# A change to a kernel

A Trainium2 kernel in raw Bass. Each change is traced through the code before it is run; then its result is given, and at the end why.

## The inputs

From the reference program:

~~~python
kernel_name = 'mk_gnn_ffn_d1_gnn_r8_678a8a'
~~~

The reference program's inputs, by name, type and shape:

~~~text
x: float32 [6250, 256]
src: int32 [100000]
dst: int32 [100000]
L0_gnn_w_in: float32 [256, 256]
L0_gnn_b_in: float32 [256]
L0_gnn_ln1_g: float32 [2, 256]
L0_gnn_ln1_b: float32 [2, 256]
L0_gnn_ln2_g: float32 [2, 256]
L0_gnn_ln2_b: float32 [2, 256]
L0_gnn_wq: float32 [2, 256, 256]
L0_gnn_bq: float32 [2, 256]
L0_gnn_wk: float32 [2, 256, 256]
L0_gnn_bk: float32 [2, 256]
L0_gnn_wv: float32 [2, 256, 256]
L0_gnn_bv: float32 [2, 256]
L0_gnn_wo: float32 [2, 256, 256]
L0_gnn_bo: float32 [2, 256]
L0_gnn_w1: float32 [2, 256, 1024]
L0_gnn_b1: float32 [2, 1024]
L0_gnn_w2: float32 [2, 1024, 256]
L0_gnn_b2: float32 [2, 256]
L0_ffn_attention_mask: float32 [8, 1, 1, 512]
L0_ffn_wr: float32 [256, 1]
L0_ffn_br: float32 [1]
L0_ffn_w1: float32 [256, 1024]
L0_ffn_b1: float32 [1024]
L0_ffn_w2: float32 [1024, 256]
L0_ffn_b2: float32 [256]
~~~

## The kernel

This version passes the check below. Parts that the changes do not touch are left out, as marked.

~~~python
from contextlib import ExitStack
import concourse.bass as bass
from concourse import mybir
ALU = mybir.AluOpType
ACT = mybir.ActivationFunctionType
AX = mybir.AxisListType
F32 = mybir.dt.float32
BF16 = mybir.dt.bfloat16
I32 = mybir.dt.int32
P = 128
N, D = 6250, 256
E = 100000
# ... lines 13 to 15 left out
EPS = 1e-5
# ... lines 17 to 22 left out
W = 2
# ... lines 24 to 30 left out
SC = -(-STEPS // P)
# ... lines 32 to 59 left out
class Progress:
# ... lines 61 to 72 left out
    def at(self, turn, step):
        lane, k, c = turn
        value = self.base[lane] + c * len(self.steps) + self.place[step]
        return value if k is None else k * len(self.steps) + value
    def wait(self, eng, turn, step, beside=None):
        if beside is not None:
            wait_beside(eng, beside, self.sems[turn[0]], self.at(turn, step))
        else:
            eng.wait_ge(self.sems[turn[0]], self.at(turn, step))
    def last_of(self, *steps):
        return max(steps, key=lambda s: self.place[s])
    def wait_turn(self, eng, turn, beside=None):
# ... lines 85 to 87 left out
        if beside is not None:
            wait_beside(eng, beside, self.sems[lane], value)
        else:
            eng.wait_ge(self.sems[lane], value)
    def tick(self, ins, turn, step):
        lane = turn[0]
        assert self.steps[self.told[lane] % len(self.steps)] == step, (step, self.steps[self.told[lane] % len(self.steps)])
        self.told[lane] += 1
        ins.then_inc(self.sems[lane], 1)
        return ins
# ... lines 98 to 104 left out
def plan_steps(nc, src, dst, dram, keep):
    with Phase(nc) as ctx:
        def sb(name, shape, dt=F32):
            return ctx.enter_context(nc.sbuf_tensor("plan_" + name, shape, dt))
        def ps(name, shape, dt=F32):
            return ctx.enter_context(nc.psum_tensor("plan_" + name, shape, dt))
        def sem(name):
            return ctx.semaphore("plan_" + name)
        padi = sb("padi", [1, 2, P], I32)
        frow_i = sb("frow_i", [1, TILES], I32)
        fblk_i = sb("fblk_i", [1, TILES], I32)
        trow_i = sb("trow_i", [1, TILES], I32)
# ... lines 117 to 122 left out
        step_i = sb("step_i", [P, SC], I32)
        step = sb("step", [P, SC])
        tile_ = sb("tile", [P, SC])
        tile_i = sb("tile_i", [P, SC], I32)
# ... lines 127 to 131 left out
        blk_i = sb("blk_i", [P, SC], I32)
        turn_i = sb("turn_i", [P, SC], I32)
        clip = sb("clip", [P, SC])
        regs_q = sb("regs_q", [P, SC], I32)
        regs_s = sb("regs_s", [P, SC], I32)
        regs_a = sb("regs_a", [P, SC, 4], I32)
        ends = sb("ends", [P, SC, 2])
        sg_i = sb("sg_i", [P, SC, P], I32)
        dg_i = sb("dg_i", [P, SC, P], I32)
# ... lines 141 to 151 left out
        tab_i = sb("tab_i", [P, SC * P], I32)
# ... lines 153 to 158 left out
        etmp = sb("etmp", [1, ETILES], I32)
        ekey = sb("ekey", [1, ETILES])
        etrow_i = sb("etrow_i", [1, ETILES], I32)
# ... lines 162 to 165 left out
        etile_i = sb("etile_i", [P, 1], I32)
        ebase = sb("ebase", [P, 1])
        eregs_f = sb("eregs_f", [P, 2])
        eregs_i = sb("eregs_i", [P, 2], I32)
# ... lines 170 to 192 left out
        def _(dve):
# ... lines 194 to 204 left out
            link(v.tensor_copy(step[:, :], step_i[:, :]))
# ... lines 206 to 213 left out
            for j in range(SC):
                link(v.tensor_scalar(cmp_[:, 1:TILES], keyb[:, 1:TILES], step[:, j:j + 1], 0.0,
                                     ALU.is_le, ALU.add, accum_out=tile_[:, j:j + 1]))
            link(v.tensor_copy(tile_i[:, :], tile_[:, :]), "tile")
            link(v.tensor_tensor(blk[:, :], step[:, :], tile_[:, :], ALU.subtract))
            link(v.tensor_scalar(base[:, :], blk[:, :], float(P), None, ALU.mult))
            link(v.tensor_scalar(clip[:, :], blk[:, :], float(BLOCKS - 1), None, ALU.min))
            link(v.tensor_scalar(regs_q[:, :], clip[:, :], float(D), None, ALU.mult))
            link(v.tensor_scalar(regs_a[:, :, 1], clip[:, :], float(QC), None, ALU.mult))
            link(v.memset(regs_a[:, :, 3], 0))
            for ahead, place in ((0, regs_s[:, :]), (SUMS - 1, regs_a[:, :, 0]), (SUMS - 2, regs_a[:, :, 2])):
                link(v.tensor_scalar(blk_i[:, :], clip[:, :], float(ahead), None, ALU.add))
                link(v.tensor_single_scalar(turn_i[:, :], blk_i[:, :], SUMS - 1, op=ALU.bitwise_and))
                link(v.tensor_scalar(place, turn_i[:, :], float(BANKED), None, ALU.mult))
# ... lines 228 to 232 left out
            link(v.tensor_scalar(d[:, :], base[:, :], float(P - 1), None, ALU.add))
# ... lines 234 to 266 left out
            link(v.tensor_scalar(ecmp[:, 1:ETILES], ekeyb[:, 1:ETILES], step[:, 0:1], 0.0,
                                 ALU.is_le, ALU.add, accum_out=etile[:, :]))
            link(v.tensor_copy(etile_i[:, :], etile[:, :]), "etile")
            link(v.tensor_tensor(ebase[:, :], step[:, 0:1], etile[:, :], ALU.subtract))
            link(v.tensor_scalar(eregs_f[:, 0:1], etile[:, :], float(QC), None, ALU.mult))
            link(v.tensor_scalar(eregs_f[:, 1:2], ebase[:, :], float(BLOCKS - 1), float(QC), ALU.min, ALU.mult))
            link(v.tensor_scalar(eregs_f[:, 1:2], eregs_f[:, 1:2], float(QC), None, ALU.add))
            link(v.tensor_copy(eregs_i[:, :], eregs_f[:, :]))
            link(v.tensor_scalar(ebase[:, :], ebase[:, :], float(P), None, ALU.mult))
# ... lines 276 to 298 left out
        def _(sp):
# ... lines 300 to 312 left out
            with nc.allow_non_contiguous_dma(reason="one address of every step"):
# ... lines 314 to 352 left out
def constants(nc, keep):
    with Phase(nc) as ctx:
        s_a = ctx.semaphore("const_a")
        s_b = ctx.semaphore("const_b")
        iota_i = ctx.enter_context(nc.sbuf_tensor("iota_i", [P, P], I32))
        part_i = ctx.enter_context(nc.sbuf_tensor("part_i", [P, 1], I32))
# ... lines 359 to 393 left out
def edge_pass(nc, layer, dram, keep):
    with Phase(nc) as ctx:
        def sb(name, shape, dt=F32):
            return ctx.enter_context(nc.sbuf_tensor(f"edge{layer}_{name}", shape, dt))
        def ps(name, shape, dt=F32):
            return ctx.enter_context(nc.psum_tensor(f"edge{layer}_{name}", shape, dt))
        def sem(name):
            return ctx.semaphore(f"edge{layer}_{name}")
        acc, qc = keep["acc"], keep["qc"]
        kv = sb("kv", [P, LANES, G, ROW])
        idx = sb("idx", [P, 4, G], I32)
# ... lines 405 to 407 left out
        regs_q = sb("regs_q", [1, 4, G], I32)
        regs_s = sb("regs_s", [1, 4, G], I32)
        regs_a = sb("regs_a", [1, 4, 4 * G], I32)
# ... lines 411 to 432 left out
        dve_p = Progress(nc, ctx, f"edge{layer}_dve", 4)
# ... lines 434 to 471 left out
        def _(sp):
# ... lines 473 to 479 left out
            def load_rel(turn, wait=True):
                if wait:
                    dve_p.wait(sp, later(turn, -2), "spread", beside=s_clear)
# ... lines 483 to 485 left out
            def load_rest(turn, wait=True):
                if wait:
                    before = later(turn, -4)
                    dve_p.wait(sp, before, f"value{PAIRS - 1}", beside=s_clear)
                    act_p.wait(sp, before, "ends1", beside=s_clear)
# ... lines 491 to 500 left out
            def store_ends(turn):
                lane = turn[0]
                act_p.wait(sp, turn, "ends1", beside=s_clear)
# ... lines 504 to 507 left out
            def load_flags(turn, wait=True):
                if wait:
                    dve_p.wait(sp, later(turn, -2), "top", beside=s_clear)
# ... lines 511 to 544 left out
        def _(pool):
            def rows(turn, first=False):
                lane = turn[0]
                for j in range(G):
                    if j == 0:
                        wait_beside(pool, s_clear, *fill(s_idx, 4, turn))
                    if not first:
                        pe_p.wait(pool, later(turn, -LANES), f"ends{j // HALF}", beside=s_clear)
# ... lines 553 to 647 left out
        def _(pe):
# ... lines 649 to 674 left out
            def body(turn, begun=4, end=False):
                places = {}
                for what, m in WEAVE:
# ... lines 678 to 689 left out
                    elif what == "turn":
                        dve_p.wait(pe, turn, f"score{PAIRS - 1}", beside=s_clear)
# ... lines 692 to 694 left out
            def rest(turn, what, m, places, earliest=False):
                lane = turn[0] % 2
                if what == "top":
                    dve_p.wait(pe, turn, "top", beside=s_clear)
# ... lines 699 to 791 left out
def merge_ends(nc, layer, dram, keep):
    with Phase(nc) as ctx:
        def sb(name, shape, dt=F32):
            return ctx.enter_context(nc.sbuf_tensor(f"merge{layer}_{name}", shape, dt))
        def ps(name, shape, dt=F32):
            return ctx.enter_context(nc.psum_tensor(f"merge{layer}_{name}", shape, dt))
        def sem(name):
            return ctx.semaphore(f"merge{layer}_{name}")
# ... lines 800 to 808 left out
        eregs = sb("eregs", [1, 2, EPAD + P], I32)
# ... lines 810 to 820 left out
        dve_p = Progress(nc, ctx, f"merge{layer}_dvep", LANES)
# ... lines 822 to 897 left out
        @block.scalar
        def _(act):
            act.wait_ge(s_v, at["below"])
            nc.scalar.activation(up[:, :], m[:, :], ACT.Exp, scale=SCALE).then_inc(s_weight, 1)
        @block.tensor
        def _(pe):
            t = nc.tensor
            for i in range(len(CUTS) - 1):
                pe.wait_ge(s_rows[i], 16)
                for u in range(CUTS[i], CUTS[i + 1]):
                    cut = slice(u * P, (u + 1) * P)
                    t.transpose(pz[:, cut], rows[:, u * QC + D:u * QC + D + H], ident[:, :])
                    mm = t.transpose(px[:, cut], rows[:, u * QC + D + H:(u + 1) * QC], ident[:, :])
            mm.then_inc(s_turned, 1)
            pe.wait_ge(s_weight, 1)
            pe.wait_ge(s_v, at["closing"])
            for u in range(ETILES):
                cut = slice(u * P, (u + 1) * P)
                for i, row in enumerate((closing[:, cut], up[:, cut])):
                    mm = t.transpose(pw[:, (2 * u + i) * H:(2 * u + i + 1) * H], row, ident[0:H, 0:H])
            mm.then_inc(s_turned, 1)
            pe.wait_ge(s_v, at[f"cut{len(CUTS) - 2}"])
            pe.wait_ge(s_regs, 16)
            def body(turns):
                tiles = values_of(nc, "PE", eregs[0:1, 0, bass.ds(number(turns[0]) + EFIRST, len(turns))],
                                  (ETILES - 1) * QC)
                for turn, at_ in zip(turns, tiles):
                    lane = turn[0]
                    dve_p.wait(pe, turn, "one_hot")
                    pe_p.tick(t.matmul(pm[lane][:, 0:QC], one_hot[:, lane, :], rows[:, bass.ds(at_, QC)],
                                       start=True, stop=True), turn, "summed")
            pairs_of(pe, body)
RSQRT_GUESS = 0x5F3759DF
NEWTON = 3
BANK = 4
ROLES = {"next": 1, "new": 0, "old": -1, "older": -2}
WEAVES = {
    "first": (("older", "qkv"), ("new", "norm_in"), ("new", "project"), ("old", "project_in"),
              ("old", "norm_q"), ("older", "qkv_out")),
    "middle": (("new", "merge"), ("new", "turn_agg"), ("new", "h_b"), ("old", "h_b2"), ("older", "qkv"),
               ("older", "qkv_out"), ("new", "attend"),
               ("old", "ffn_2"), ("new", "attended"), ("new", "norm_ff"), ("new", "ffn_1"),
               ("old", "ffn_out"), ("old", "norm_q"), ("new", "ffn_1b")),
    "last": (("new", "merge"), ("new", "turn_agg"), ("new", "h_b"), ("old", "h_b2"), ("older", "out_1"),
             ("older", "gate"), ("older", "out_1b"), ("new", "attend"), ("old", "ffn_2"), ("new", "attended"),
             ("older", "out_2"), ("new", "norm_ff"), ("new", "ffn_1"), ("older", "y_out"), ("old", "ffn_out"),
             ("old", "norm_out"), ("new", "ffn_1b")),
}
class RoleProgress:
    def __init__(self, nc, ctx, name, weave, steps):
        self.of = {}
        for role in ROLES:
            mine = [s for which, stage in weave if which == role for s in steps.get(stage, ())]
            if mine:
                progress = Progress(nc, ctx, f"{name}_{role}", 2)
                progress.begin(mine)
                self.of.update({s: progress for s in mine})
    def wait(self, eng, turn, step, beside=None):
        self.of[step].wait(eng, turn, step, beside)
    def tick(self, ins, turn, step):
        return self.of[step].tick(ins, turn, step)
def node_pass(nc, kind, a, dram, keep):
    weave = WEAVES[kind]
    layer = 0 if kind != "last" else 1
    nxt = 0 if kind == "first" else 1
    with Phase(nc) as ctx:
        def sb(name, shape, dt=F32):
            return ctx.enter_context(nc.sbuf_tensor(f"{kind}_{name}", shape, dt))
        def ps(name, shape, dt=F32):
            return ctx.enter_context(nc.psum_tensor(f"{kind}_{name}", shape, dt))
        def sem(name):
            return ctx.semaphore(f"{kind}_{name}")
        acc, qc, ident, self_ = keep["acc"], keep["qc"], keep["ident"], keep["self"]
        x = sb("x", [P, 2, W, D])
        h = sb("h", [P, 2, W, D])
        xn = sb("xn", [P, 2, W, D])
        xt = sb("xt", [P, 2, 2 * W * P])
        st = sb("st", [P, 2, W, 6])
        mv = sb("mv", [P, 2, W, 2])
        var = sb("var", [P, 2, W])
        minus_half = sb("minus_half", [P, 2, W])
        half_bits = sb("half_bits", [P, 2, W], I32)
        yy = sb("yy", [P, 2, W])
        rs = sb("rs", [P, 2, W])
        tmp = sb("tmp", [P, 2, W, D])
        pt = [ps(f"pt{i}", [P, 2 * W * P]) for i in range(2)]
        pp = [ps(f"pp{i}", [P, W * D]) for i in range(2)]
        ph = [ps(f"ph{i}", [P, 1024]) for i in range(2)]
        loads = []
        def col_of(name, vec):
            n = vec.shape[0] // P
            t = sb(name, [P, n])
            loads.append((t[:, :], vec.rearrange("(c p) -> p c", p=P)))
            return t
        def row_of(name, vec, into=None):
            n = vec.shape[0]
            t = sb(name, [P, n]) if into is None else into
            loads.append((t[:, 0:n] if into is None else into, vec.partition_broadcast(P)))
            return t
        def mat_of(name, mat, into=None):
            c = mat.shape[0] // P
            t = sb(name, [P, c, mat.shape[1]])[:, :, :] if into is None else into
            loads.append((t, mat.rearrange("(c p) n -> p c n", p=P)))
            return t
        if kind == "first":
            w_in = mat_of("w_in", a["L0_gnn_w_in"])
            b_in = row_of("b_in", a["L0_gnn_b_in"])
        if kind != "last":
            w_qkv = sb("w_qkv", [P, 2, 3 * D])
            b_qkv = sb("b_qkv", [P, 3 * D])
            for i, n in enumerate("qkv"):
                mat_of("", a[f"L0_gnn_w{n}"][nxt], w_qkv[:, :, i * D:(i + 1) * D])
                row_of("", a[f"L0_gnn_b{n}"][nxt], b_qkv[:, i * D:(i + 1) * D])
            g1 = col_of("g1", a["L0_gnn_ln1_g"][nxt])
            b1n = col_of("b1n", a["L0_gnn_ln1_b"][nxt])
            kv_out = sb("kv_out", [P, 2, W, KV])
        if kind != "first":
            w_o = mat_of("w_o", a["L0_gnn_wo"][layer])
            b_o = row_of("b_o", a["L0_gnn_bo"][layer])
            w_1 = mat_of("w_1", a["L0_gnn_w1"][layer])
            b_1 = col_of("b_1", a["L0_gnn_b1"][layer])
            w_2 = mat_of("w_2", a["L0_gnn_w2"][layer])
            b_2 = row_of("b_2", a["L0_gnn_b2"][layer])
            g2 = col_of("g2", a["L0_gnn_ln2_g"][layer])
            b2n = col_of("b2n", a["L0_gnn_ln2_b"][layer])
            h_in = sb("h_in", [P, 2, W, D])
            v_in = sb("v_in", [P, 2, W, D])
            agg_x = sb("agg_x", [P, 2 * W * P])
            agg = sb("agg", [P, 2, W, D])
            zm = sb("zm", [P, NBLK, 2, H])
            mx = sb("mx", [P, NBLK, H])
            has = sb("has", [P, NBLK, H])
            ee = sb("ee", [P, NBLK, 2, H])
            hid = sb("hid", [P, 2, W * FF])
        if kind == "last":
            f_1 = mat_of("f_1", a["L0_ffn_w1"])
            f_b1 = col_of("f_b1", a["L0_ffn_b1"])
            f_2 = mat_of("f_2", a["L0_ffn_w2"])
            f_b2 = row_of("f_b2", a["L0_ffn_b2"])
            w_r = row_of("w_r", a["L0_ffn_wr"].rearrange("d o -> (d o)"))
            b_r = row_of("b_r", a["L0_ffn_br"])
            gate = sb("gate", [P, 2, W])
            scratch = sb("scratch", [P, W, D])
        s_weights = sem("weights")
        s_factors = sem("factors")
        s_exp = sem("exp")
        s_zero = sem("zero")
        s_blank = sem("blank")
        s_x = [sem(f"x{i}") for i in range(2)]
        s_h = [sem(f"h{i}") for i in range(2)]
        s_v = [sem(f"v{i}") for i in range(2)]
        s_hout = [sem(f"h_out{i}") for i in range(2)]
        s_kvout = [sem(f"kv_out{i}") for i in range(2)]
# ... lines 1051 to 1058 stand in the diff
            "h_b": ["h_b"], "h_b2": ["h_b2"] + (["h_x"] if kind == "last" else []),
            "merge": ["agg_scaled", "v_scaled", "merged"],
            "attended": ["attended"],
            "norm_ff": norm_steps("ff"),
            "ffn_out": ["ffn"], "norm_out": norm_steps("out"),
            "gate": ["weighed", "base", "gate0", "gate", "gate_kept"], "y_out": ["y_b", "y0", "y1"],
        }
        pe_steps = {
            "norm_in": ["in_t"], "project": ["in_p"], "norm_q": ["q_t"], "qkv": ["qkv0", "qkv1"],
            "turn_agg": ["agg_t"], "attend": ["attend"], "norm_ff": ["ff_t"],
            "ffn_1": ["ffn_1_0", "ffn_1_1"], "ffn_1b": ["ffn_1_2", "ffn_1_3"], "ffn_2": ["ffn_2"],
            "norm_out": ["out_t"], "out_1": ["out_1_0", "out_1_1"], "out_1b": ["out_1_2", "out_1_3"],
            "out_2": ["out_2"],
        }
        act_steps = {
            "norm_in": ["in_x"], "norm_q": ["q_x0", "q_x"],
            "turn_agg": ["agg_x"], "norm_ff": ["ff_x0", "ff_x"],
            "ffn_1": [f"gelu{i}" for i in range(BANK)], "ffn_1b": [f"gelu{i}" for i in range(BANK, FF // P)],
# ... lines 1077 to 1082 stand in the diff
        def later(turn, n):
            lane, k, c = turn
            b = 2 * c + lane + n
            return (b % 2, k, b // 2)
        def exists(turn):
            return turn[1] is not None or 0 <= 2 * turn[2] + turn[0] < TURNS
        def woven(do, turn):
            for role, stage in weave:
                if exists(later(turn, ROLES[role])):
                    do(later(turn, ROLES[role]), stage)
        def blocks_of(eng, do):
            for b in range(-1, 4):
                woven(do, later((0, None, 0), b))
            with eng.Fori(2, TURNS // 2) as k:
                for lane in range(2):
                    woven(do, (lane, k, 0))
            for b in range(TURNS - 1, TURNS + 2):
                woven(do, later((0, None, 0), b))
        def number(turn, scale=1):
            lane, k, c = turn
            b = (2 * c + lane) * scale
            return b if k is None else k * (2 * scale) + b
        def landed(eng, sems, turn, beside=None):
            lane, k, c = turn
            value = 16 * (c + 1) if k is None else k * 16 + 16 * (c + 1)
            if beside is None:
                eng.wait_ge(sems[lane], value)
            else:
                wait_beside(eng, beside, sems[lane], value)
        def stored_before(eng, sems, turn):
            lane, k, c = turn
            if k is not None or c > 0:
                eng.wait_ge(sems[lane], 16 * c if k is None else k * 16 + 16 * c)
        before_exp = 4
        block = ctx.enter_context(nc.Block())
        @block.sync
        def _(sp):
            def rows_of(table, turn, cut=slice(0, D)):
                return table[bass.ds(number(turn, W * P), W * P), cut].rearrange("(w p) d -> p w d", p=P)
            def load(turn, first=False, final=False):
                lane = turn[0]
                before = later(turn, -2)
                if kind != "middle":
                    if not first:
                        dve_p.wait(sp, before, "in_normed1" if kind == "first" else "h_x", beside=s_zero)
                    if final:
                        sp.dma_start(x[0:LAST, lane, 0, :], a["x"][(TURNS - 1) * W * P:N, :]).then_inc(s_x[lane], 16)
                    else:
                        sp.dma_start(x[:, lane, :, :], rows_of(a["x"], turn)).then_inc(s_x[lane], 16)
                if kind != "first":
                    if not first:
                        dve_p.wait(sp, before, "merged", beside=s_zero)
                        dve_p.wait(sp, before, "h_b", beside=s_zero)
                    sp.dma_start(h_in[:, lane, :, :], rows_of(dram["h"], turn)).then_inc(s_h[lane], 16)
                    sp.dma_start(v_in[:, lane, :, :], rows_of(dram["kv"], turn, slice(D, KV))).then_inc(s_v[lane], 16)
            def store_h(turn):
                lane = turn[0]
                dve_p.wait(sp, turn, "h" if kind == "first" else "ffn", beside=s_zero)
                sp.dma_start(rows_of(dram["h"], turn), h[:, lane, :, :]).then_inc(s_hout[lane], 16)
            def store_kv(turn):
                lane = turn[0]
                dve_p.wait(sp, turn, "kv1", beside=s_zero)
                sp.dma_start(rows_of(dram["kv"], turn, slice(0, KV)), kv_out[:, lane, :, :])\
                    .then_inc(s_kvout[lane], 16)
            def one(turn, b=None):
                if exists(later(turn, 1)):
                    load(later(turn, 1), first=b is not None and b < 1, final=b == TURNS - 2)
                if kind != "last":
                    if exists(later(turn, -1)):
                        store_h(later(turn, -1))
                    if exists(later(turn, -2)):
                        store_kv(later(turn, -2))
            sp.wait_ge(s_zero, 1)
            for b in range(-1, 4):
                one(later((0, None, 0), b), b)
            with sp.Fori(2, TURNS // 2 - 1) as k:
                for lane in range(2):
                    one((lane, k, 0))
            for b in range(TURNS - 3, TURNS + 2):
                one(later((0, None, 0), b), b)
            if kind != "last":
                for s in (s_hout, s_kvout):
                    landed(sp, s, (0, None, TURNS // 2))
                    landed(sp, s, (1, None, TURNS // 2 - 1))
        @block.gpsimd
        def _(pool):
# ... lines 1169 to 1174 stand in the diff
            def step(ins, turn, name):
                dve_p.tick(ins, turn, name)
                dve_p.wait(dve, turn, name)
            def norm(turn, rows, tag):
                i = turn[0]
                for w in range(W):
                    dve_p.tick(v.bn_stats(out=st[:, i, w, :], in_=rows[:, w, :]), turn, f"{tag}_stats{w}")
                dve_p.wait(dve, turn, f"{tag}_stats{W - 1}", beside=s_weights)
# ... lines 1183 to 1201 stand in the diff
                dve_p.wait(dve, turn, f"{tag}_normed{W - 1}")
            def heads(ap):
                return ap.rearrange("p w (h d) -> p w h d", h=H)
            def per_head(ap):
                return bc(ap.unsqueeze(3), [P, W, H, DH])
            def each(row):
                return bc(row.unsqueeze(1), [P, W, D])
            def do(turn, stage):
                i = turn[0]
                xi, hi, ti = x[:, i, :, :], h[:, i, :, :], tmp[:, i, :, :]
                prod = pp[i][:, :].rearrange("p (w d) -> p w d", w=W)
                if stage == "norm_in":
                    landed(dve, s_x, turn)
                    if exists(later(turn, -2)):
                        pe_p.wait(dve, later(turn, -2), "q_t")
                    norm(turn, xi, "in")
                elif stage == "project_in":
                    stored_before(dve, s_hout, turn)
                    pe_p.wait(dve, turn, "in_p")
                    step(v.tensor_tensor(hi, prod, each(b_in[:, :]), ALU.add), turn, "h")
                elif stage == "norm_q":
                    norm(turn, hi, "q")
                elif stage == "qkv_out":
                    stored_before(dve, s_kvout, turn)
                    q = qc[:, bass.ds(number(turn, W * D), W * D)].rearrange("p (w d) -> p w d", w=W)
                    for w in range(W):
                        pe_p.wait(dve, turn, f"qkv{w}")
                        dve_p.tick(v.tensor_tensor(kv_out[:, i, w, :], ph[w][:, D:3 * D], b_qkv[:, D:3 * D], ALU.add),
                                   turn, f"kv{w}")
                        dve_p.tick(v.tensor_tensor(q[:, w, :], ph[w][:, 0:D], b_qkv[:, 0:D], ALU.add), turn, f"q{w}")
                    dve_p.wait(dve, turn, f"q{W - 1}", beside=s_weights)
                    dve_p.tick(v.tensor_tensor(ti, q, kv_out[:, i, :, 0:D], ALU.mult), turn, "qk")
                    dve_p.wait(dve, turn, "qk", beside=s_weights)
                    step(v.tensor_reduce(self_[:, bass.ds(number(turn, W * H), W * H)]
                                         .rearrange("p (w h) -> p w h", w=W), heads(ti), AX.X, ALU.add), turn, "self")
                elif stage == "merge":
                    if exists(later(turn, -2)):
                        pe_p.wait(dve, later(turn, -2), "agg_t")
                    landed(dve, s_v, turn)
                    by = zm[:, :, :, :].rearrange("p b c h -> p (b c h)")[:, bass.ds(number(turn, 2 * W * H), 2 * W * H)]
                    by = by.rearrange("p (w c h) -> p w c h", w=W, c=2)
                    summed = acc[:, bass.ds(number(turn, W * QC) + QC, W * QC)].rearrange("p (w n) -> p w n", w=W)
                    dve_p.tick(v.tensor_tensor(heads(agg[:, i, :, :]), heads(summed[:, :, 0:D]),
                                               per_head(by[:, :, 0, :]), ALU.mult), turn, "agg_scaled")
                    step(v.tensor_tensor(heads(v_in[:, i, :, :]), heads(v_in[:, i, :, :]), per_head(by[:, :, 1, :]),
                                         ALU.mult), turn, "v_scaled")
                    step(v.tensor_tensor(agg[:, i, :, :], agg[:, i, :, :], v_in[:, i, :, :], ALU.add), turn, "merged")
                elif stage == "h_b":
                    landed(dve, s_h, turn)
                    if kind == "middle":
                        stored_before(dve, s_hout, turn)
                    dve_p.tick(v.tensor_tensor(hi, h_in[:, i, :, :], each(b_o[:, :]), ALU.add), turn, "h_b")
                elif stage == "h_b2":
                    step(v.tensor_tensor(hi, hi, each(b_2[:, :]), ALU.add), turn, "h_b2")
                    if kind == "last":
                        landed(dve, s_x, turn)
                        dve_p.tick(v.tensor_tensor(hi, hi, xi, ALU.add), turn, "h_x")
                elif stage == "attended":
                    dve_p.wait(dve, turn, "h_b")
                    pe_p.wait(dve, turn, "attend")
                    step(v.tensor_tensor(hi, hi, prod, ALU.add), turn, "attended")
                elif stage == "norm_ff":
                    norm(turn, hi, "ff")
                elif stage == "ffn_out":
                    pe_p.wait(dve, turn, "ffn_2")
                    if kind == "last":
                        dve_p.wait(dve, turn, "h_x")
                        step(v.tensor_tensor(ti, hi, prod, ALU.add), turn, "ffn")
                    else:
                        step(v.tensor_tensor(hi, hi, prod, ALU.add), turn, "ffn")
                elif stage == "norm_out":
                    norm(turn, ti, "out")
                elif stage == "gate":
                    dve_p.tick(v.tensor_tensor(scratch[:, :, :], xn[:, i, :, :], each(w_r[:, :]), ALU.mult), turn,
                               "weighed")
                    base = qc[:, bass.ds(number(turn, W * D), W * D)].rearrange("p (w d) -> p w d", w=W)
                    dve_p.tick(v.tensor_tensor(base, ti, xn[:, i, :, :], ALU.add), turn, "base")
                    dve_p.wait(dve, turn, "weighed")
                    step(v.tensor_reduce(gate[:, i, :], scratch[:, :, :], AX.X, ALU.add), turn, "gate0")
                    step(v.tensor_tensor(gate[:, i, :], gate[:, i, :], bc(b_r[:, :], [P, W]), ALU.add), turn, "gate")
                    dve_p.tick(v.tensor_copy(keep["gates"][:, bass.ds(number(turn, W), W)], gate[:, i, :]),
                               turn, "gate_kept")
                elif stage == "y_out":
                    pe_p.wait(dve, turn, "out_2")
                    step(v.tensor_tensor(scratch[:, :, :], prod, each(f_b2[:, :]), ALU.add), turn, "y_b")
# ... lines 1287 to 1312 left out
            if kind == "first":
                v.memset(acc[:, NBLK * QC:(NBLK + 1) * QC], 0.0).then_inc(s_blank, 1)
            v.memset(x[:, :, :, :], 0.0).then_inc(s_zero, 1)
            if kind != "first":
                factors()
            dve.wait_ge(s_weights, 16 * len(loads))
            blocks_of(dve, do)
        @block.tensor
        def _(pe):
# ... lines 1322 to 1354 left out
            def banks_free(turn, bank, stage):
                users = {"qkv": [(1, act_p, "gelu{}")] if kind == "middle" else [],
                         "ffn": ([(-2, dve_p, "q{}")] if kind == "middle" else [(-2, act_p, "gelu_out{}")]),
# ... lines 1358 to 1363 left out
                if stage == "qkv" and kind == "first" and exists(later(turn, -1)):
                    dve_p.wait(pe, later(turn, -1), f"q{bank // 2}")
            def do(turn, stage):
                i = turn[0]
                if stage in ("norm_in", "norm_q", "norm_ff", "norm_out"):
                    tag = stage[5:]
                    dve_p.wait(pe, turn, f"{tag}_normed{W - 1}")
                    turn_rows(turn, xn[:, i, :, :], f"{tag}_t")
                elif stage == "project":
                    act_p.wait(pe, turn, "in_x")
                    project(turn, xt[:, i, :], w_in, "in_p")
                elif stage == "qkv":
                    act_p.wait(pe, turn, "q_x")
                    for w in range(W):
                        banks_free(turn, 2 * w + 1, "qkv")
                        for at, n in ((0, 512), (512, D)):
                            for half in range(2):
                                mm = t.matmul(ph[w][:, at:at + n], rows_t(xt[:, i, :], half, w),
                                              w_qkv[:, half, at:at + n], start=(half == 0), stop=(half == 1))
                        pe_p.tick(mm, turn, f"qkv{w}")
                elif stage == "turn_agg":
                    if exists(later(turn, -2)):
                        act_p.wait(pe, later(turn, -2), "q_x" if kind == "middle" else "out_x")
                    dve_p.wait(pe, turn, "merged")
                    turn_rows(turn, agg[:, i, :, :], "agg_t")
                elif stage == "attend":
                    act_p.wait(pe, turn, "agg_x")
                    project(turn, agg_x, w_o, "attend")
                elif stage in ("ffn_1", "ffn_1b"):
                    if stage == "ffn_1":
                        act_p.wait(pe, turn, "ff_x")
                    for bank in (0, 1) if stage == "ffn_1" else (2, 3):
                        banks_free(turn, bank, "ffn")
                        hidden(turn, w_1, "ffn_1", bank)
                elif stage == "ffn_2":
                    if kind == "last" and exists(later(turn, -2)):
                        dve_p.wait(pe, later(turn, -2), "y_b")
                    output(turn, w_2, "ffn_2", "gelu")
                elif stage in ("out_1", "out_1b"):
                    if stage == "out_1":
                        act_p.wait(pe, turn, "out_x")
                    for bank in (0, 1) if stage == "out_1" else (2, 3):
                        banks_free(turn, bank, "out")
                        hidden(turn, f_1, "out_1", bank)
                elif stage == "out_2":
                    if exists(later(turn, 2)):
                        dve_p.wait(pe, later(turn, 2), "attended")
                    output(turn, f_2, "out_2", "gelu_out")
            pe.wait_ge(s_weights, 16 * len(loads))
            blocks_of(pe, do)
        @block.scalar
        def _(act):
            s = nc.scalar
            def do(turn, stage):
                i = turn[0]
                if stage in ("norm_in", "norm_out", "turn_agg"):
                    tag = {"norm_in": "in", "norm_out": "out", "turn_agg": "agg"}[stage]
                    pe_p.wait(act, turn, f"{tag}_t")
                    act_p.tick(s.copy(agg_x[:, :] if tag == "agg" else xt[:, i, :], pt[i][:, :]), turn, f"{tag}_x")
                elif stage in ("norm_q", "norm_ff"):
                    tag, g, b = ("q", g1, b1n) if stage == "norm_q" else ("ff", g2, b2n)
                    pe_p.wait(act, turn, f"{tag}_t")
                    for half in range(2):
                        cut = slice(half * W * P, (half + 1) * W * P)
                        act_p.tick(s.activation(xt[:, i, cut], pt[i][:, cut], ACT.Identity,
                                                bias=b[:, half:half + 1], scale=g[:, half:half + 1]),
                                   turn, f"{tag}_x" if half else f"{tag}_x0")
                elif stage in ("ffn_1", "ffn_1b", "out_1", "out_1b"):
                    pe_name, name, func, bias = (("ffn_1", "gelu", ACT.Gelu, b_1) if stage in ("ffn_1", "ffn_1b") else
                                                 ("out_1", "gelu_out", ACT.Gelu_apprx_tanh, f_b1))
                    first = BANK if stage in ("ffn_1b", "out_1b") else 0
                    for c in range(first, first + BANK):
                        if c % 2 == 0:
                            pe_p.wait(act, turn, f"{pe_name}_{c // 2}")
                        at = (c % BANK) * W * P
                        act_p.tick(s.activation(hid[:, i, c * W * P:(c + 1) * W * P], ph[c // BANK][:, at:at + W * P],
                                                func, bias=bias[:, c:c + 1]), turn, f"{name}{c}")
            if kind != "first":
# ... lines 1442 to 1444 left out
            blocks_of(act, do)
def select_and_store(nc, dram, keep, out):
    with Phase(nc) as ctx:
        def sb(name, shape, dt=F32):
            return ctx.enter_context(nc.sbuf_tensor(f"final_{name}", shape, dt))
        def sem(name):
            return ctx.semaphore(f"final_{name}")
        acc, qc, gates = keep["acc"], keep["qc"], keep["gates"]
        node_i = sb("node_i", [P, BLOCKS], I32)
# ... lines 1454 to 1460 left out
        before = sb("before", [P, P])
        sign = sb("sign", [P, 1])
        rank = sb("rank", [P, 1])
        digit_i = sb("digit_i", [P, DIGITS], I32)
        cand = sb("cand", [P, DIGITS], I32)
        theta = sb("theta", [P, 1], I32)
        step_up = sb("step_up", [P, 1], I32)
# ... lines 1468 to 1475 left out
        run = sb("run", [P, BLOCKS])
# ... lines 1477 to 1506 left out
        def _(dve):
# ... lines 1508 to 1522 left out
            link(v.tensor_scalar(valid[:, :], node_i[:, :], float(N), None, ALU.is_lt))
# ... lines 1524 to 1527 left out
            link(v.tensor_scalar(take_f[:, :], total[:, :], float(TOPK), None, ALU.is_ge))
            link(v.tensor_scalar(sign[:, :], take_f[:, :], 2.0, -1.0, ALU.mult, ALU.add))
            link(v.tensor_scalar(rank[:, :], take_f[:, :], float(2 * TOPK - N - 1), float(N - TOPK + 1),
# ... lines 1531 to 1533 left out
            for low in range(31 - DIGIT, -DIGIT, -DIGIT):
# ... lines 1535 to 1547 left out
                link(v.tensor_scalar(step_up[:, :], take_f[:, :], float(1 << low), None, ALU.mult))
# ... lines 1549 to 1553 left out
            link(v.tensor_scalar(rank[:, :], total[:, :], -1.0, float(TOPK), ALU.mult, ALU.add))
# ... lines 1555 to 1603 left out
def build(nc, a, out):
    with ExitStack() as ctx:
        def sb(name, shape, dt=F32):
            return ctx.enter_context(nc.sbuf_tensor(name, shape, dt))
# ... lines 1608 to 1611 left out
        dram = {"src": dr("src_padded", (TILES * P,), I32), "dst": dr("dst_padded", (TILES * P,), I32),
                "ends": dr("step_ends", (SC * P * 2,)), "regs_q": dr("step_regs_q", (SC * P,), I32),
                "regs_s": dr("step_regs_s", (SC * P,), I32), "regs_a": dr("step_regs_a", (SC * P, 4), I32),
                "rel": dr("step_rel", (SC * P, P), BF16), "flags": dr("step_flags", (2, SC * P, P)),
                "idx": dr("step_src", (P, SC * P), I32), "tab": dr("step_tab", (P, SC * P, 4)),
                "erows": dr("end_rows", (ENDS, QC)), "eregs": dr("end_regs", (2, EPAD + P), I32),
# ... lines 1618 to 1629 left out
def kernel(**inputs):
# ... lines 1631 to 1635 left out
    for name, value in inputs.items():
        a = _np.ascontiguousarray(value)
        arrays[f"in_{name}"] = a
        args[name] = nc.dram_tensor(f"in_{name}", a.shape, mybir.dt.from_np(a.dtype), kind="ExternalInput").ap()
    out = nc.dram_tensor("out_0", _OUT[0], F32, kind="ExternalOutput").ap()
# ... lines 1641 to 1643 left out
~~~

## The check

Each version is built for the chip and then run in the instruction-level simulator with its race detector on. The run must end, and the outputs must be finite and agree with the reference within bounds. A version can fail by a data race, a semaphore race, a deadlock, NaN or inf, wrong values, a read of memory that it has not written, or a refusal by the build. The simulator fills memory that was never written with NaN and refuses most reads of bytes that still belong to an earlier tile.

## Change 1, to the kernel above

~~~diff
--- before.py
+++ after.py
@@ -1051,8 +1051,7 @@
         def norm_steps(tag):
             return [f"{tag}_{s}" for s in
                     [f"stats{w}" for w in range(W)] + [f"moments{w}" for w in range(W)] +
-                    ["var", "minus_half", "bits", "guess"] +
-                    [f"{x}{n}" for n in range(NEWTON) for x in ("square", "scaled", "newton")] + [f"normed{w}" for w in range(W)]]
+                    ["minus_half", "square", "scaled", "newton"] + [f"normed{w}" for w in range(W)]]
         dve_steps = {
             "norm_in": norm_steps("in"), "project_in": ["h"], "norm_q": norm_steps("q"),
             "qkv_out": ["kv0", "q0", "kv1", "q1", "qk", "self"],
@@ -1077,6 +1076,8 @@
             "norm_out": ["out_x"],
             "out_1": [f"gelu_out{i}" for i in range(BANK)], "out_1b": [f"gelu_out{i}" for i in range(BANK, FF // P)],
         }
+        pool_steps = {stage: [f"{stage[5:]}_guess"] for stage in ("norm_in", "norm_q", "norm_ff", "norm_out")}
+        pool_p = RoleProgress(nc, ctx, f"{kind}_pool", weave, pool_steps)
         dve_p = RoleProgress(nc, ctx, f"{kind}_dve", weave, dve_steps)
         pe_p = RoleProgress(nc, ctx, f"{kind}_pe", weave, pe_steps)
         act_p = RoleProgress(nc, ctx, f"{kind}_act", weave, act_steps)
@@ -1169,6 +1170,14 @@
             with nc.allow_non_contiguous_dma(reason="biases and gains as columns"):
                 for tile_, source in loads:
                     pool.dma_start(tile_, source).then_inc(s_weights, 16)
+            def do(turn, stage):
+                i = turn[0]
+                if stage in ("norm_in", "norm_q", "norm_ff", "norm_out"):
+                    tag = stage[5:]
+                    dve_p.wait(pool, turn, f"{tag}_moments{W - 1}", beside=s_zero)
+                    pool_p.tick(nc.gpsimd.tensor_scalar(rs[:, i, :], mv[:, i, :, 1], EPS, -0.5, ALU.add, ALU.pow),
+                                turn, f"{tag}_guess")
+            blocks_of(pool, do)
         @block.vector
         def _(dve):
             v = nc.vector
@@ -1183,19 +1192,13 @@
                 for w in range(W):
                     dve_p.tick(v.bn_aggr(out=mv[:, i, w, :], in_=st[:, i, w, :]), turn, f"{tag}_moments{w}")
                 dve_p.wait(dve, turn, f"{tag}_moments{W - 1}", beside=s_weights)
-                dve_p.tick(v.tensor_scalar(var[:, i, :], mv[:, i, :, 1], EPS, None, ALU.add), turn, f"{tag}_var")
-                step(v.tensor_scalar(minus_half[:, i, :], mv[:, i, :, 1], EPS, -0.5, ALU.add, ALU.mult),
-                     turn, f"{tag}_minus_half")
-                step(v.tensor_single_scalar(half_bits[:, i, :], var[:, i, :].bitcast(I32), 1,
-                                            op=ALU.logical_shift_right), turn, f"{tag}_bits")
-                step(v.tensor_scalar(rs[:, i, :].bitcast(I32), half_bits[:, i, :], -1.0, float(RSQRT_GUESS),
-                                     ALU.mult, ALU.add), turn, f"{tag}_guess")
-                for n in range(NEWTON):
-                    step(v.tensor_tensor(yy[:, i, :], rs[:, i, :], rs[:, i, :], ALU.mult), turn, f"{tag}_square{n}")
-                    step(v.tensor_tensor(yy[:, i, :], yy[:, i, :], minus_half[:, i, :], ALU.mult), turn,
-                         f"{tag}_scaled{n}")
-                    step(v.scalar_tensor_tensor(out=rs[:, i, :], in0=yy[:, i, :], scalar=1.5, in1=rs[:, i, :],
-                                                op0=ALU.add, op1=ALU.mult), turn, f"{tag}_newton{n}")
+                dve_p.tick(v.tensor_scalar(minus_half[:, i, :], mv[:, i, :, 1], EPS, -0.5, ALU.add, ALU.mult),
+                           turn, f"{tag}_minus_half")
+                pool_p.wait(dve, turn, f"{tag}_guess")
+                step(v.tensor_tensor(yy[:, i, :], rs[:, i, :], rs[:, i, :], ALU.mult), turn, f"{tag}_square")
+                step(v.tensor_tensor(yy[:, i, :], yy[:, i, :], minus_half[:, i, :], ALU.mult), turn, f"{tag}_scaled")
+                step(v.scalar_tensor_tensor(out=rs[:, i, :], in0=yy[:, i, :], scalar=1.5, in1=rs[:, i, :],
+                                            op0=ALU.add, op1=ALU.mult), turn, f"{tag}_newton")
                 for w in range(W):
                     dve_p.tick(v.tensor_scalar(xn[:, i, w, :], rows[:, w, :], mv[:, i, w, 0:1], rs[:, i, w:w + 1],
                                                ALU.subtract, ALU.mult), turn, f"{tag}_normed{w}")
~~~

### Trace

1. The hunks in order.
   - `norm_steps`: the `var`, `bits` and `guess` steps and three Newton rounds become `minus_half, square, scaled, newton`. It touches the counts of the `dve_p` semaphores.
   - `pool_steps` and `pool_p`: a new `RoleProgress`, one `{tag}_guess` step for each norm stage, with two lane semaphores per role that has one.
   - `block.gpsimd`: a `do` that reads `mv[:, i, :, 1]` and writes `rs[:, i, :]`, run by `blocks_of(pool, do)`.
   - `norm` on Vector: `var`, the bit shift, the integer guess and two Newton rounds go. A wait on `pool_p` comes in. `var` and `half_bits` stay allocated but unused. No SBUF tensor or PSUM bank is added.

2. Step names against ticks. With W = 2 the list is stats0, stats1, moments0, moments1, minus_half, square, scaled, newton, normed0, normed1, which is 10 names. `norm` ticks two `bn_stats`, two `bn_aggr`, `minus_half`, then three `step` calls, then two normed. That is 10 ticks in the same order, so the assertion in `tick` holds. Values come from `self.place[step]` and `len(self.steps)`, so other engines' waits such as `"in_normed1"` and `f"{tag}_normed{W - 1}"` are recomputed. Any count written as a constant would have to sit in omitted lines; every printed wait goes by name.

3. `pool_p` by kind. "first" has `("new", "norm_in")` and `("old", "norm_q")`. "middle" has new `norm_ff` and old `norm_q`. "last" has new `norm_ff` and old `norm_out`. Each gives two roles of one step, so 4 semaphores. In "last" the Vector, Tensor and Scalar progress objects have at most three roles of two lanes each, 18, plus 4 for Pool and 15 named ones. This phase's sum is 37, far below 256. `{stage[5:]}` gives `in`, `q`, `ff` and `out`, matching `tag` in `norm`.

4. Does the loop arithmetic on Pool match? N = 6250 and a turn of 256 rows gives 25 turns. `blocks_of` unrolls b = -1..3, loops k = 2..11, then unrolls b = 24, 25, 26. For "first", b = -1 exists for no norm role. At b = 0, new norm_in of turn 0 runs. At b = 1 come norm_in of turn 1 and norm_q of turn 0. With one step per role, turn (lane 0, k = 5, c = 0) is Pool's sixth guess of that role and lane for "new" (turns 0, 2, ..., 10). The value in `at` is k times 1 plus the base plus the step's place: five earlier guesses and this one. For "old", `later((0,k,0), -1)` is (1, k, -1), i.e. turn 2k-1, and c = -1 enters the value. At b = 24 turn 24 gets its norm_in and turn 23 its norm_q; at b = 25 turn 24 gets norm_q. Vector walks the same `woven` list, so its waits meet the same number of Pool ticks. The body of `begin` is left out, but it takes the step list and is used the same way for all four objects.

5. Can Pool and Vector wait for each other in a circle? Per b, Vector in "middle" reaches norm_ff(new) then norm_q(old); Pool, filtering the same weave, reaches them in that order. "first" gives norm_in(new), norm_q(old); "last" gives norm_ff(new), norm_out(old). For each, Vector ticks `moments1` before `pool_p.wait(dve, turn, f"{tag}_guess")`, and Pool needs only `moments1` (and whatever `s_zero` asks). The weight DMAs are issued on Pool before `blocks_of(pool, do)`, so `dve.wait_ge(s_weights, 16 * len(loads))` does not depend on any guess. No cycle.

6. The wait form `beside=s_zero` on Pool. The body of `wait_beside` is left out. `s_zero` is incremented once, by the memset of `x` on Vector, and SP waits on it for 1. If the form also looks at `s_zero`, Vector raises it before its first norm and independently of Pool, so the wait can be met. There is no second increment in the printed code that could meet it instead.

7. Read of `mv` on Pool: who writes it? `bn_aggr` for w = 0 and 1 writes `mv[:, i, w, :]`, both ticked on the role's semaphore. The wait for `moments1` covers both, since each increment is attached to its instruction and Vector is strict FIFO. Next overwrite: a later norm on the same lane. Vector cannot get there without `pool_p.wait`, which is met by the completion of the Pool instruction that read `mv`. Vector's own `minus_half` reads `mv` alongside Pool, and these two reads of an SBUF tensor do not conflict.

8. Write of `rs` on Pool against earlier Vector reads. The last readers are the two `normed` instructions of the preceding norm on that lane, for example norm_ff of turn 4 before norm_q of turn 4. `norm` ends with `dve_p.wait(dve, turn, f"{tag}_normed{W - 1}")`, so those reads are finished before Vector issues the next `bn_stats`. The later `moments1` increment carries that to Pool. The different role semaphores do not matter, because Vector's own wait stands between. Vector's Newton write of `rs` lies before that same wait. The write is ordered.

9. Vector's chain after the change. `square` reads `rs` after the Pool wait. The Trainium skill warns that the Vector drain does not make a same-engine read after write safe, so `minus_half` needs attention: it is only ticked. `scaled` reads it after `step` has waited for `square`, one count higher on the same semaphore. That count cannot be reached without `minus_half`'s increment. `scaled` and `newton` each use `step`, so `yy` and `rs` are settled before their readers, and `normed` follows the wait on `newton`. The removed `var` and `bits` waits protected only tensors that are no longer read. Two Pool instructions never depend on each other's output, and between two guesses that write the same `rs` stand Vector's wait for the first and Pool's wait for the later `moments1`, so the Q7 cores' lack of ordering is harmless.

10. Is the Pool instruction legal? Both tensors lie in SBUF, not PSUM, which Pool cannot touch. Both are fp32, [128, 2]; the input steps 2 elements along the partition and starts at a multiple of 4 bytes. Immediates are `EPS` and -0.5 with ADD then POW. The Trainium skill does not say which engines accept POW in a tensor_scalar; this is the residual risk, and the printed code cannot close it.

11. Values. The guess is (v + eps)^-0.5. The Newton round gives y(1.5 - 0.5(v + eps)y²), since `minus_half` is -0.5(v + eps) and 1.5 is added before multiplying by `rs`. From an accurate power the result stays at fp32 accuracy, and even a relative error of 1e-3 becomes about 1.5e-6. A zero variance gives about 316, finite. In the last turn, rows past the 106 loaded ones keep turn 22's finite `x`, so in the "first" pass their variance is ordinary. A negative v + eps would give NaN, but a population variance from `bn_aggr` is not below -1e-5 for ordinary rows.

12. Weighing. No ordering fault, count mismatch or cycle was found. The riskiest new access is Pool's write of `rs`, closed by Vector's wait on `normed{W - 1}` at the end of each norm and Pool's wait on `moments{W - 1}`. What remains is acceptance of POW on Pool, and the omitted wait helper and `begin`. The forecast is that the version passes.

Verdict before the run: it passes the check (chance of passing: 85 in 100).

### Result

The version was refused by the build.

~~~text
AssertionError: tensor_scalar on nc.gpsimd: op0=add and op1=pow must each be one of bypass, add, subtract, mult, max, min, is_equal, is_gt, is_ge, is_le, is_lt, the Pool engine's TENSOR_SCALAR op set (neuron-cc: NCC_IXCG966 "Instruction engine check failed (Pool)"; a bit-vector op pair is a Vector-engine-only form there, NCC_IBIR766). not_equal and the bit-vector ops run on nc.vector.tensor_scalar; divide, pow, mod and abs_max on neither engine's tensor_scalar
  line 1180, in _: blocks_of(pool, do)
  line 1096, in blocks_of: woven(do, later((0, None, 0), b))
  line 1093, in woven: do(later(turn, ROLES[role]), stage)
  line 1178, in do: pool_p.tick(nc.gpsimd.tensor_scalar(rs[:, i, :], mv[:, i, :, 1], EPS, -0.5, ALU.add, ALU.pow),
~~~

## Trying a fix

The message refuses the `nc.gpsimd.tensor_scalar` with op0=add and op1=pow, reached from `blocks_of(pool, do)` while the kernel is built, so no wait or value was tested. Pool's printed set holds add, subtract, mult, max, min and comparisons. Step 10 left this question open. The change's `ALU.pow` line set it off; moving it to Vector would not help, since neither engine's `tensor_scalar` takes pow. This repair supplies the same inverse root with add and mult, accurate enough for Vector's single remaining round. The old integer guess fits: -0.5 times the variance bits replaces the shift, which Pool also lacks. Two Newton rounds on Pool then precede Vector's one, totalling the old three. Refining on Pool keeps Vector's shortened chain. One printed line serves all norms.

~~~diff
--- before.py
+++ after.py
@@ -1077,5 +1077,7 @@
             "out_1": [f"gelu_out{i}" for i in range(BANK)], "out_1b": [f"gelu_out{i}" for i in range(BANK, FF // P)],
         }
-        pool_steps = {stage: [f"{stage[5:]}_guess"] for stage in ("norm_in", "norm_q", "norm_ff", "norm_out")}
+        pool_steps = {stage: [f"{stage[5:]}_{s}" for s in ["var", "bits"] +
+                              [f"{x}{n}" for n in range(NEWTON - 1) for x in ("square", "scaled", "factor", "guess")]]
+                      for stage in ("norm_in", "norm_q", "norm_ff", "norm_out")}
         pool_p = RoleProgress(nc, ctx, f"{kind}_pool", weave, pool_steps)
         dve_p = RoleProgress(nc, ctx, f"{kind}_dve", weave, dve_steps)
@@ -1176,6 +1178,16 @@
                     tag = stage[5:]
                     dve_p.wait(pool, turn, f"{tag}_moments{W - 1}", beside=s_zero)
-                    pool_p.tick(nc.gpsimd.tensor_scalar(rs[:, i, :], mv[:, i, :, 1], EPS, -0.5, ALU.add, ALU.pow),
-                                turn, f"{tag}_guess")
+                    def step(ins, name):
+                        pool_p.tick(ins, turn, f"{tag}_{name}")
+                        pool_p.wait(pool, turn, f"{tag}_{name}")
+                    g = nc.gpsimd
+                    step(g.tensor_scalar(var[:, i, :], mv[:, i, :, 1], EPS, None, ALU.add), "var")
+                    step(g.tensor_scalar(rs[:, i, :].bitcast(I32), var[:, i, :].bitcast(I32), -0.5,
+                                         float(RSQRT_GUESS), ALU.mult, ALU.add), "bits")
+                    for n in range(NEWTON - 1):
+                        step(g.tensor_tensor(yy[:, i, :], rs[:, i, :], rs[:, i, :], ALU.mult), f"square{n}")
+                        step(g.tensor_tensor(yy[:, i, :], yy[:, i, :], var[:, i, :], ALU.mult), f"scaled{n}")
+                        step(g.tensor_scalar(yy[:, i, :], yy[:, i, :], -0.5, 1.5, ALU.mult, ALU.add), f"factor{n}")
+                        step(g.tensor_tensor(rs[:, i, :], rs[:, i, :], yy[:, i, :], ALU.mult), f"guess{n}")
             blocks_of(pool, do)
         @block.vector
@@ -1195,5 +1207,5 @@
                 dve_p.tick(v.tensor_scalar(minus_half[:, i, :], mv[:, i, :, 1], EPS, -0.5, ALU.add, ALU.mult),
                            turn, f"{tag}_minus_half")
-                pool_p.wait(dve, turn, f"{tag}_guess")
+                pool_p.wait(dve, turn, f"{tag}_guess{NEWTON - 2}")
                 step(v.tensor_tensor(yy[:, i, :], rs[:, i, :], rs[:, i, :], ALU.mult), turn, f"{tag}_square")
                 step(v.tensor_tensor(yy[:, i, :], yy[:, i, :], minus_half[:, i, :], ALU.mult), turn, f"{tag}_scaled")
~~~

Only add and mult remain on Pool. Each norm now ticks ten Pool steps in list order, and every dependent instruction follows a wait. Vector touches `yy` and `rs` only after `guess1`; its earlier accesses end before `moments1`. `var` is Pool's alone, and no space or semaphore is added. Three rounds in all should match the old accuracy. The remaining risks are Pool's handling of the int32 views and the left-out progress helpers. Chance of passing: 83 in 100.

The patched version passed the check.

The run confirms that Pool accepts add and mult in `tensor_scalar`, the int32 views included, and that the outputs stay within bounds; nothing was run on a chip. The patch cures the fault for the check. It gives up the direct power: one planned Pool instruction becomes ten, each waited for, while Vector keeps its single Newton round. The run did not compare the old and new accuracy of the guess.

## Why change 1 failed

The operator set belongs to the instruction form on its engine, and the builder tests both operators of the pair, so an allowed first operator does not excuse the second. The assertion arises while the unrolled part of `blocks_of` is traced, likely at turn 0's `norm_in` of "first".

Before the change the inverse root was built on Vector from add, mult and a logical shift.

On a chip. The build refuses this version, so no program exists and nothing reaches a chip.

The trace in hindsight. Step 10 met the deciding line and named acceptance of POW "the residual risk", yet step 12 let it weigh little and forecast a pass at 85. Both operators are printed in the added line, but Pool's `tensor_scalar` set is printed only in the message. With that set at hand, holding each operator against it decides the case before any ordering question; without it, the open point deserved more weight. A caution was also printed: the replaced code reached the reciprocal square root through `RSQRT_GUESS` and Newton rounds, and no printed line of the passing kernel uses `ALU.pow`. That is a hint, not proof.

Step 9 speaks of "removed `var` and `bits` waits". `bits` had a wait through `step`, but `var` was only ticked, and the wait on `minus_half` after it covered it. The counts in steps 2 to 4 (10 names, 37 semaphores, 25 turns) hold up on recount. The patched version leaves Vector's 10 names and the 37 semaphores as they are, and raises Pool's steps per norm from one to ten.

To carry over. When a change moves arithmetic to another engine or brings in a new ALU op, check each op against the set that the engine's particular instruction form accepts: here pow was refused in Pool's `tensor_scalar`, and by the message Vector's form refuses it too, while Pool's accepted add and mult. An operator that no printed passing line uses deserves real weight in the forecast.
